# A change to a kernel

A Trainium2 kernel in Tile for eight cores. Each change is traced through the code before it is run; then its result is given, and at the end why.

## The inputs

From the reference program:

~~~python
kernel_name = 'mk_seq_postln_d1_jaxref_r8_2b4ec6'
~~~

The reference program's inputs, by name, type and shape, before any split over the cores:

~~~text
L0_attn_hidden_states: bfloat16 [8, 1024, 128]
L0_attn_q_w: bfloat16 [1024, 128]
L0_attn_k_w: bfloat16 [256, 128]
L0_attn_v_w: bfloat16 [256, 128]
L0_attn_o_w: bfloat16 [128, 1024]
L0_attn_dw_r: bfloat16 [128, 1, 7]
L0_attn_pw_r: bfloat16 [128, 128]
L0_attn_dw_i: bfloat16 [128, 1, 7]
L0_attn_pw_i: bfloat16 [128, 128]
L0_attn_gate_w: bfloat16 [128, 128]
L0_attn_alpha_raw: bfloat16 [1]
L0_ffn_centroid: bfloat16 [8, 128]
L0_ffn_Wg: bfloat16 [8, 128, 342]
L0_ffn_bg: bfloat16 [8, 342]
L0_ffn_W1: bfloat16 [8, 128, 342]
L0_ffn_b1: bfloat16 [8, 342]
L0_ffn_W2: bfloat16 [8, 342, 128]
L0_ffn_b2: bfloat16 [8, 128]
~~~

## The kernel

This version passes the check below.

~~~python
import numpy as np
import ml_dtypes
import concourse.bass as bass
import concourse.tile as tile
from concourse import mybir
F32 = mybir.dt.float32
BF = mybir.dt.bfloat16
FH = mybir.dt.float16
ACT = mybir.ActivationFunctionType
OP = mybir.AluOpType
AX = mybir.AxisListType
CORES = ("core_a", "core_b", "hbm")
EPS = 1e-5
NE, D, HF = 8, 128, 342
NR = 22
HP = 16 * NR
class _Sched:
    LAT = {"PE": 195, "Act": 165, "DVE": 145, "Pool": 140}
    def __init__(self):
        self.t, self.banks = {}, {}
    def add(self, name, eng, dur, deps, emit, prio, bank=None, ready=None):
        self.t[name] = dict(eng=(eng,), dur={eng: dur}, deps=deps, emit=emit, prio=prio, bank=bank, ready=ready, flex=False)
    def flex(self, name, dur, deps, emit, prio):
        self.t[name] = dict(eng=tuple(dur), dur=dur, deps=deps, emit=emit, prio=prio, bank=None, ready=None, flex=True)
    def either(self, name, deps, emit, prio, pair):
        self.flex(name, {"DVE": 335, "Pool": 1107}, deps, emit, prio)
        self.t[name]["pair"] = pair
    def gate(self, k, deps, emit_v, emit_a, emit_m):
        self.t[f"t{k}"] = dict(eng=("DVE", "Act"), dur={"DVE": 663, "Act": 571}, deps=deps, emit=None, prio=50 + k, bank=None, ready=None, flex=False,
                               gate=(k, emit_v, emit_a, emit_m))
    def run(self):
        free = {e: 0 for e in ("PE", "Act", "DVE", "Pool")}
        done, end, log = {}, {}, []
        held = {b: None for b in self.banks}
        todo = dict(self.t)
        now = 0
        while todo:
            started = True
            while started:
                started = False
                for e in ("PE", "Act", "DVE", "Pool"):
                    if free[e] > now:
                        continue
                    best = None
                    for name, t in todo.items():
                        if e not in t["eng"]:
                            continue
                        deps = t["deps"]
                        g = t.get("gate")
                        if g is not None and e == "Act":
                            if free["DVE"] < now + 100 or any(x in todo and all(done.get(d, 1e9) <= now for d in todo[x]["deps"]) for x in self.silus):
                                continue
                            deps = deps[:1]
                        if any(done.get(d, 1e9) > now for d in deps):
                            continue
                        if t["bank"] is not None and not any(self._free(b, held, end, now) for b in held):
                            continue
                        if best is None or t["prio"] < todo[best]["prio"]:
                            best = name
                    if best is None:
                        continue
                    t = todo[best]
                    if t["prio"] >= 45 and any(
                        e in x["eng"] and x["prio"] < 45 and max((done.get(d, 1e9) for d in x["deps"]), default=0) < now + 0.6 * t["dur"][e] for x in todo.values()
                    ):
                        continue
                    todo.pop(best)
                    dur = t["dur"][e]
                    if "pair" in t and e == "DVE":
                        k = int(best[1:])
                        p = f"w{k ^ 1}"
                        if p in todo and all(done.get(d, 1e9) <= now for d in todo[p]["deps"]):
                            todo.pop(p)
                            dur = 602
                            end[p] = now + dur
                            done[p] = now + dur + self.LAT[e]
                            t = dict(t, flex=False, emit=t["pair"])
                    free[e] = now + dur
                    end[best] = now + dur
                    done[best] = now + (t["ready"] or dur) + self.LAT[e]
                    emit = t["emit"]
                    g = t.get("gate")
                    if g is not None:
                        k, ev, ea, em = g
                        if e == "DVE":
                            emit = ev
                            done[f"h{k}"] = done[best]
                        else:
                            emit = ea
                            todo[f"h{k}"] = dict(eng=("DVE", "Pool") if not self.pool_busy(done, todo, now) else ("DVE",), dur={"DVE": 335, "Pool": 1107}, deps=[best, f"s{k}"], emit=em,
                                                 prio=50 + k, bank=None, ready=None, flex=True)
                    if t["flex"]:
                        emit = (lambda f, e_: lambda: f(e_))(emit, e)
                    if t["bank"] is not None:
                        b = next(b for b in held if self._free(b, held, end, now))
                        held[b] = t["bank"]
                        emit = (lambda f, b_: lambda: f(b_))(emit, b)
                    log.append((now, len(log), emit))
                    started = True
            nxt = [v for v in free.values() if v > now] + [v for v in done.values() if v > now] + [v + 150 for v in end.values() if v + 150 > now]
            now = min(nxt)
        for _, _, emit in sorted(log, key=lambda x: x[:2]):
            emit()
    def pool_busy(self, done, todo, now):
        return done.get("WB0", 1e9) <= now
    def _free(self, b, held, end, now):
        need = self.banks[b] if held[b] is None else [held[b]]
        return all(end.get(n, 1e9) + 150 <= now for n in need)
    @property
    def silus(self):
        return [n for n in self.t if n[0] == "s" and n[1:].isdigit()]
def input_shard_spec():
    return {"L0_attn_hidden_states": (CORES, None, None)}
def _tables():
    t = np.arange(64)
    ang = 2 * np.pi * np.outer(np.arange(33), t) / 64
    fr, fi = np.cos(ang), -np.sin(ang)
    low = np.zeros((128, 2, 2, 4))
    high = np.zeros((128, 2, 2, 29))
    for c in range(2):
        rows = slice(64 * c, 64 * c + 64)
        for ri, f in enumerate((fr, fi)):
            low[rows, ri, c, :] = f[:4].T
            high[rows, ri, c, :] = f[4:].T
    low = low.reshape(128, 16)
    low_hi = low.astype(np.float16)
    low_lo = (low - low_hi.astype(np.float64)).astype(np.float16)
    f16 = lambda v: v.astype(np.float16)
    b16 = lambda v: v.astype(ml_dtypes.bfloat16).view(np.float16)
    eye = np.eye(128)
    tab1 = np.concatenate([low_hi, low_lo, f16(high.reshape(128, 116)), b16(eye)], 1)
    wt = np.full(33, 2.0)
    wt[0] = wt[32] = 1.0
    mr = wt[:, None] * np.cos(ang) / 64
    mi = -wt[:, None] * np.sin(ang) / 64
    mi[0] = mi[32] = 0.0
    mhigh = np.zeros((2, 2, 32, 2, 64))
    mlow = np.zeros((2, 16, 4, 16, 64))
    for ri, m in enumerate((mr, mi)):
        for c in range(2):
            mhigh[ri, c, :29, c, :] = 0.5 * m[4:]
        for n in range(16):
            mlow[ri, n, :, n, :] = m[:4]
    tab3 = np.concatenate([mhigh.reshape(128, 128), mlow.reshape(128, 1024)], 1).astype(np.float16)
    n_of = (np.arange(64) // 4)
    left = np.zeros((128, 128))
    right = np.zeros((128, 64))
    for n in range(16):
        left[n] = np.tile(n_of == n, 2)
        right[n] = np.where(n_of > n, -1e30, 0.0)
    tab2 = np.concatenate([f16(eye), b16(left), b16(right)], 1)
    return tab1, tab2, tab3
def kernel(tc, ins, outs):
    nc = tc.nc
    a = {k[len("L0_attn_"):]: v for k, v in ins.items() if k.startswith("L0_attn_")}
    m = {k[len("L0_ffn_"):]: v for k, v in ins.items() if k.startswith("L0_ffn_")}
    out = outs[0]
    tab1_np, tab2_np, tab3_np = _tables()
    tab1_d = nc.inline_tensor(tab1_np, name="tab1_c")
    tab2_d = nc.inline_tensor(tab2_np, name="tab2_c")
    tab3_d = nc.inline_tensor(tab3_np, name="tab3_c")
    with (
        tc.tile_pool(name="c", bufs=1) as cp,
        tc.tile_pool(name="w", bufs=4) as wp,
        tc.tile_pool(name="dr", bufs=1, space=bass.MemoryType.DRAM) as dp,
        tc.tile_pool(name="ps", bufs=1, space=bass.MemoryType.PSUM) as pp,
    ):
        def ct(shape, dt, name):
            return cp.tile(shape, dt, name=name)
        def bank(b, shape, dt, name):
            return pp.tile(shape, dt, name=name, tag=f"b{b}")
        warm = ct([128, 512], BF, "warm")
        nc.vector.memset(warm[:], 0.0)
        wps_ = bank(7, [128, 512], F32, "warmp")
        for _ in range(9):
            nc.tensor.matmul(wps_[:], lhsT=warm[:, 0:128], rhs=warm[:], start=True, stop=True)
        x_sb = ct([128, 8, 128], BF, "x_sb")
        xv = a["hidden_states"].rearrange("o (j p) c -> p (o j) c", p=128)
        tab1 = ct([128, 276], FH, "tab1")
        tab2 = ct([128, 320], FH, "tab2")
        tab3 = ct([128, 1152], FH, "tab3")
        qw = ct([128, 8, 128], BF, "qw")
        kw = ct([128, 2, 128], BF, "kw")
        vw = ct([128, 2, 128], BF, "vw")
        ow = ct([128, 1024], BF, "ow")
        sm = ct([128, 3, 128], BF, "sm")
        dw = ct([128, 2, 7], BF, "dw")
        al = ct([128, 1], BF, "al")
        cen = ct([8, 128], BF, "cen")
        bias = ct([128, 2, NR], BF, "bias")
        wg = ct([128, NE, HP], BF, "wg")
        w1 = ct([128, NE, HP], BF, "w1")
        w2 = ct([128, NR, 128], BF, "w2")
        nc.sync.dma_start(out=x_sb[:, 0:4], in_=xv[:, 0:4])
        nc.scalar.dma_start(out=tab1[:], in_=tab1_d[:, :])
        nc.gpsimd.dma_start(out=dw[:, 0], in_=a["dw_r"].rearrange("c o k -> c (o k)"))
        nc.gpsimd.dma_start(out=dw[:, 1], in_=a["dw_i"].rearrange("c o k -> c (o k)"))
        nc.sync.dma_start(out=x_sb[:, 4:8], in_=xv[:, 4:8])
        nc.scalar.dma_start(out=qw[:], in_=a["q_w"].rearrange("(p i) c -> p i c", i=8))
        nc.sync.dma_start(out=kw[:], in_=a["k_w"].rearrange("(p i) c -> p i c", i=2))
        nc.scalar.dma_start(out=tab2[:], in_=tab2_d[:, :])
        nc.sync.dma_start(out=vw[:], in_=a["v_w"].rearrange("(p i) c -> p i c", i=2))
        nc.gpsimd.dma_start(out=sm[:, 2], in_=a["gate_w"][:, :])
        nc.sync.dma_start(out=sm[:, 0], in_=a["pw_r"][:, :])
        nc.sync.dma_start(out=sm[:, 1], in_=a["pw_i"][:, :])
        nc.sync.dma_start(out=ow[:], in_=a["o_w"][:, :])
        nc.sync.dma_start(out=tab3[:], in_=tab3_d[:, :])
        nc.sync.dma_start(out=al[:], in_=a["alpha_raw"][:].partition_broadcast(128))
        nc.sync.dma_start(out=cen[:], in_=m["centroid"][:, :])
        eyeb, eyeh = tab1[:, 148:276].bitcast(BF), tab2[:, 0:128]
        mleft, mright = tab2[0:16, 128:256].bitcast(BF), tab2[0:16, 256:320].bitcast(BF)
        mhigh = tab3[:, 0:128]
        braw = ct([8, 2, HP], BF, "braw")
        nc.vector.memset(braw[:], 0.0)
        nc.vector.memset(braw[:, 0, HF:HF + 1], 32.0)
        nc.vector.memset(braw[:, 1, HF:HF + 1], 1 / 32)
        for i, k in enumerate(("bg", "b1")):
            nc.sync.dma_start(out=braw[:, i, 0:HF], in_=m[k][:, :])
        nc.vector.memset(w2[:, 12:NR], 0.0)
        nc.vector.memset(wg[:, :, HF:HP], 0.0)
        nc.vector.memset(w1[:, :, HF:HP], 0.0)
        for e0 in (0, 4):
            nc.sync.dma_start(out=wg[:, e0:e0 + 4, 0:HF], in_=m["Wg"][e0:e0 + 4].rearrange("e d h -> d e h"))
            nc.sync.dma_start(out=w1[:, e0:e0 + 4, 0:HF], in_=m["W1"][e0:e0 + 4].rearrange("e d h -> d e h"))
        hb = 15 * NR
        bd = dp.tile([2, NE, HP], BF, name="bd")
        for e in range(NE):
            nc.sync.dma_start(out=w2[16 * e:16 * e + 15].rearrange("q r d -> q (r d)"), in_=m["W2"][e, 0:hb].rearrange("(q r) d -> q (r d)", r=NR))
        w2v = w2[:].rearrange("(e q) r d -> e q r d", q=16)
        nc.sync.dma_start(out=w2v[:, 15, 0:HF - hb], in_=m["W2"][:, hb:HF])
        nc.sync.dma_start(out=w2v[:, 15, HF - hb], in_=m["b2"][:, :])
        xp = ct([128, 2, 16, 35], FH, "xp")
        y = ct([128, 2, 16, 32], FH, "y")
        ones = ct([128, 128], BF, "ones")
        epst = ct([128, 1], F32, "epst")
        nc.gpsimd.memset(xp[:, :, :, 0:6], 0.0)
        nc.gpsimd.memset(y[:, :, :, 29:32], 0.0)
        nc.gpsimd.memset(ones[:], 1.0)
        nc.gpsimd.memset(epst[:], EPS)
        eye2 = ct([128, 128], BF, "eye2")
        eyef = ct([128, 128], F32, "eyef")
        eyen = ct([128, 128], BF, "eyen")
        diag = ct([128, 2, 7, 128], BF, "diag")
        dwf = ct([128, 2, 7], F32, "dwf")
        x16 = ct([128, 2, 8, 8], FH, "x16")
        mean = ct([128, 8, 2, 2, 32], FH, "mean")
        def make_diag(ri):
            nc.gpsimd.tensor_tensor(out=diag[:, ri], in0=eyeb.unsqueeze(1).to_broadcast([128, 7, 128]),
                                    in1=dwf[:, ri].unsqueeze(2).to_broadcast([128, 7, 128]), op=OP.mult)
        def mm(out, lhsT, rhs, start=False, stop=True):
            nc.tensor.matmul(out, lhsT=lhsT, rhs=rhs, start=start, stop=stop, skip_group_check=True)
        ENG = mybir.EngineType
        with tc.manual_schedule(engines={ENG.PE, ENG.Activation, ENG.DVE, ENG.Pool}):
            ind = ct([32, 4, 128], BF, "ind")
            nc.gpsimd.tensor_copy(out=ind[:].rearrange("p j (e q) -> p (j e) q", q=16), in_=eyeb[0:32, 0:32].unsqueeze(2).to_broadcast([32, 32, 16]))
            nc.gpsimd.tensor_copy(out=dwf[:], in_=dw[:])
            make_diag(0)
            nc.vector.tensor_copy(out=eyef[:], in_=eyeb)
            nc.vector.tensor_scalar(out=eye2[:], in0=eyeb, scalar1=2.0, scalar2=None, op0=OP.mult)
            nc.vector.tensor_scalar(out=eyen[:], in0=eyeb, scalar1=-1.0, scalar2=None, op0=OP.mult)
            lowp = bank(6, [128, 8, 2, 8], F32, "lowp")
            for j in range(8):
                mm(lowp[:, j], x_sb[:, j], tab1[:, 0:16], start=(j == 0), stop=False)
                mm(lowp[:, j], x_sb[:, j], tab1[:, 16:32])
            lowv = lowp[:].rearrange("p j r t -> p r j t")
            xlh = ct([128, 2, 8, 8], BF, "xlh")
            xll = ct([128, 2, 8, 8], BF, "xll")
            xlh2 = xlh[:].rearrange("p r j t -> p (r j t)")
            xll2 = xll[:].rearrange("p r j t -> p (r j t)")
            nc.vector.tensor_copy(out=xlh[:], in_=lowv)
            nc.vector.tensor_sub(out=xll[:], in0=lowv, in1=xlh[:])
            qwT = ct([128, 8, 128], BF, "qwT")
            kwT = ct([128, 256], BF, "kwT")
            qwv = qwT[:].rearrange("c a (b q i) -> c i (a b) q", b=2, i=8)
            pk = bank(2, [128, 2, 128], BF, "pt_k")
            pts_q = [bank(half, [128, 4, 128], BF, f"pt_q{half}") for half in range(2)]
            for i in range(4):
                nc.tensor.transpose(pts_q[0][:, i], qw[:, i], eyeb)
            for i in range(2):
                nc.tensor.transpose(pk[:, i], kw[:, i], eyeb)
            for i in range(4):
                nc.tensor.transpose(pts_q[1][:, i], qw[:, 4 + i], eyeb)
            nc.vector.tensor_copy(out=qwv[:, 0:4], in_=pts_q[0][:].rearrange("c i (h q) -> c i h q", q=8))
            nc.scalar.copy(out=kwT[:].rearrange("c (p i) -> c i p", i=2), in_=pk[:])
            nc.scalar.copy(out=qwv[:, 4:8], in_=pts_q[1][:].rearrange("c i (h q) -> c i h q", q=8))
            nc.scalar.copy(out=x16[:], in_=lowv)
            for d2 in range(2):
                nc.gpsimd.tensor_copy(out=mean[:, :, d2], in_=x16[:, 0].rearrange("p j (c k) -> p j c k", c=2)[:, :, :, 0:1].to_broadcast([128, 8, 2, 32]))
            make_diag(1)
            hp = [bank(3 + b, [128, 2, 4, 58], F32, f"hp{b}") for b in range(2)]
            for j in range(8):
                mm(hp[j // 4][:, :, j % 4], x_sb[:, j], tab1[:, 32:148].rearrange("p (r c) -> p r c", r=2), start=(j % 4 == 0))
            for b, eng_copy in enumerate((nc.scalar.copy, nc.vector.tensor_copy)):
                eng_copy(out=xp[:, :, 8 * b:8 * b + 8, 6:35], in_=hp[b][:].rearrange("p r j (c l) -> p r (j c) l", c=2))
            qT = ct([128, 8, 128], F32, "qT")
            kT = ct([128, 4, 128], F32, "kT")
            kp = bank(2, [128, 4, 128], F32, "kp")
            for v in range(4):
                for lohi, xx in enumerate((xlh2, xll2)):
                    for half in range(2):
                        mm(kp[64 * half:64 * half + 64, v], kwT[:, 64 * v:64 * v + 64], xx, start=(v == 0 and lohi == 0), stop=(lohi == 1))
            nc.scalar.copy(out=kT[:], in_=kp[:])
            def q_mm(b):
                qp = bank(1 - b, [128, 4, 128], F32, f"qp{b}")
                for i in range(4):
                    mm(qp[:, i], qwT[:, 4 * b + i], xlh2, start=(i == 0), stop=False)
                    mm(qp[:, i], qwT[:, 4 * b + i], xll2)
                (nc.scalar.copy if b else nc.vector.tensor_copy)(out=qT[:, 4 * b:4 * b + 4], in_=qp[:])
            q_mm(0)
            q_mm(1)
            vwT = ct([128, 256], BF, "vwT")
            smT = ct([128, 3, 128], BF, "smT")
            owT = ct([128, 8, 128], BF, "owT")
            pts = bank(6, [128, 8, 128], BF, "pt_s")
            for i in (2, 0, 1):
                nc.tensor.transpose(pts[:, i], sm[:, i], eyeb)
            for i in range(2):
                nc.tensor.transpose(pts[:, 3 + i], vw[:, i], eyeb)
            nc.vector.tensor_copy(out=smT[:], in_=pts[:, 0:3])
            nc.scalar.copy(out=vwT[:].rearrange("c (p i) -> c i p", i=2), in_=pts[:, 3:5])
            S = [bank((5, 7)[par], [128, 8, 64], F32, f"S{par}") for par in range(2)]
            for par in range(2):
                mm(S[par][:], mleft, mright.unsqueeze(1).to_broadcast([16, 8, 64]), start=True, stop=False)
            for p in range(8):
                for par in range(2):
                    r = slice(64 * par, 64 * par + 64)
                    for ri in range(2):
                        c = slice(64 * ri, 64 * ri + 64)
                        mm(S[par][c, p], qT[r, p, c], kT[r, p // 2, c])
            tg = ct([128, 8, 128], FH, "tg")
            alp = ct([128, 1], F32, "alp")
            v16 = ct([128, 2, 256], FH, "v16")
            nm = [wp.tile([128, 8], BF, name=f"nm{par}", bufs=1) for par in range(2)]
            P = [wp.tile([128, 8, 64], FH, name=f"P{par}", bufs=1) for par in range(2)]
            P16 = [wp.tile([128, 8, 64], FH, name=f"P16{par}", bufs=1) for par in range(2)]
            sme = wp.tile([128, 2, 8], F32, name="sme", bufs=1)
            smr = wp.tile([128, 2, 8], FH, name="smr", bufs=1)
            PT = [ct([128, 4, 128], FH, f"PT{par}") for par in range(2)]
            oT = ct([128, 2, 4, 128], FH, "oT")
            ht = ct([128, 8, 128], FH, "ht")
            A16 = ct([128, 128], FH, "A16")
            cpz, hh, zs = {}, {}, {}
            def gate_mm(b):
                gp = bank((2, 0)[b], [128, 4, 128], F32, f"gp{b}")
                for i in range(4):
                    mm(gp[:, i], mean[:, 4 * b + i].rearrange("p d c l -> p (d c l)"), smT[:, 2], start=(i == 0))
                nc.scalar.activation(out=tg[:, 4 * b:4 * b + 4], in_=gp[:], func=ACT.Tanh, scale=0.5 / 64)
            def conv(b, k0, k1):
                if b not in cpz:
                    cpz[b] = bank((1, 4)[b], [128, 2, 8, 29], F32, f"cp{b}")
                for k in range(k0, k1):
                    ri, j = divmod(k, 7)
                    mm(cpz[b][:, ri], diag[:, ri, j], xp[:, ri, 8 * b:8 * b + 8, j:j + 29], start=(k == 0), stop=(j == 6))
            def gelu(b):
                nc.scalar.activation(out=y[:, :, 8 * b:8 * b + 8, 0:29], in_=cpz[b][:], func=ACT.Gelu)
            def sub_max(par):
                mm(S[par][:], eyeb, nm[par][:].unsqueeze(2).to_broadcast([128, 8, 64]))
                nc.scalar.activation(out=P[par][:], in_=S[par][:], func=ACT.Exp, scale=0.125)
            def transpose_p(par):
                ptp = bank((4, 6)[par], [128, 4, 128], FH, f"ptp{par}")
                for i in range(4):
                    nc.tensor.transpose(ptp[:, i], P16[par][:, 2 * i:2 * i + 2].rearrange("p h k -> p (h k)"), eyeh)
                nc.vector.tensor_copy(out=PT[par][:], in_=ptp[:])
            def hh_mm(b):
                hh[b] = bank((1, 0)[b], [128, 4, 128], F32, f"hh{b}")
                for i in range(4):
                    j = 4 * b + i
                    for ri in range(2):
                        mm(hh[b][64 * ri:64 * ri + 64, i], y[:, ri, 2 * j:2 * j + 2].rearrange("p c l -> p (c l)"), smT[:, ri], start=(i == 0))
            def ht_mul(b):
                nc.vector.scalar_tensor_tensor(out=ht[:, 4 * b:4 * b + 4], in0=tg[:, 4 * b:4 * b + 4], scalar=1.0, in1=hh[b][:], op0=OP.add, op1=OP.mult)
            def z_pre(k):
                zs[k] = bank((3, 5, 4, 1)[k], [128, 2, 128], F32, f"z{k}")
                mm(zs[k][:], eye2[:], x_sb[:, 2 * k:2 * k + 2], start=True, stop=False)
            def z_high(k):
                mm(zs[k][:], mhigh, ht[:, 2 * k:2 * k + 2], stop=False)
            def z_low(k):
                for j in (2 * k, 2 * k + 1):
                    mm(zs[k][:, j % 2], tab3[:, 128 + 128 * j:256 + 128 * j], A16[:])
            for par in range(2):
                nc.vector.tensor_reduce(out=nm[par][:], in_=S[par][:], axis=AX.X, op=OP.max, negate=True)
            gate_mm(0)
            nc.scalar.activation(out=alp[:], in_=al[:], func=ACT.Tanh, scale=0.5)
            vp = bank(4, [128, 2, 256], F32, "vp")
            for ri in range(2):
                for half in range(2):
                    mm(vp[64 * half:64 * half + 64, ri], x16[:, ri].rearrange("p j t -> p (j t)"), vwT[:], start=(ri == 0))
            nc.vector.tensor_copy(out=v16[:], in_=vp[:])
            conv(0, 0, 2)
            sub_max(0)
            conv(0, 2, 4)
            sub_max(1)
            nc.scalar.preload_act_table(ACT.Gelu)
            nc.gpsimd.dma_start(out=bd[:].rearrange("i e h -> e i h"), in_=braw[:])
            nc.gpsimd.tensor_scalar(out=alp[:], in0=alp[:], scalar1=1.0, scalar2=0.5, op0=OP.add, op1=OP.mult)
            nc.gpsimd.dma_start(out=bias[:], in_=bd[:].rearrange("i e (q r) -> (e q) i r", r=NR))
            for par in range(2):
                nc.vector.reduce_sum(out=sme[:, par], in_=P[par][:], axis=AX.X)
            with nc.allow_low_precision(reason="as fine as the fp16 weights"):
                for par in range(2):
                    nc.vector.reciprocal(out=smr[:, par], in_=sme[:, par])
            for par in range(2):
                nc.vector.tensor_tensor(out=P16[par][:], in0=P[par][:], in1=smr[:, par].unsqueeze(2).to_broadcast([128, 8, 64]), op=OP.mult)
            conv(0, 4, 6)
            transpose_p(0)
            conv(0, 6, 8)
            transpose_p(1)
            conv(0, 8, 14)
            gelu(0)
            cT = ct([128, 8], BF, "cT")
            csh = ct([128, 8], BF, "csh")
            csl = ct([128, 8], BF, "csl")
            csq = ct([128, 8], F32, "csq")
            biasf = ct([128, 2, NR], F32, "biasf")
            cps = bank(2, [128, 8], BF, "cps")
            nc.tensor.transpose(cps[:], cen[:], eyeb[0:8, 0:8])
            nc.vector.tensor_scalar(out=cT[:], in0=cps[:], scalar1=-2.0, scalar2=None, op0=OP.mult)
            nc.gpsimd.tensor_tensor(out=csq[:], in0=cT[:], in1=cT[:], op=OP.mult)
            nc.gpsimd.tensor_scalar(out=csq[:], in0=csq[:], scalar1=0.25, scalar2=None, op0=OP.mult)
            nc.gpsimd.tensor_copy(out=csh[:], in_=csq[:])
            nc.gpsimd.tensor_tensor(out=csl[:], in0=csq[:], in1=csh[:], op=OP.subtract)
            nc.gpsimd.tensor_copy(out=biasf[:], in_=bias[:])
            gate_mm(1)
            opb = [bank((5, 7)[a_], [128, 4, 128], F32, f"op{a_}") for a_ in range(2)]
            for v in range(4):
                for ri in range(2):
                    for a_ in range(2):
                        for par in range(2):
                            mm(opb[a_][64 * par:64 * par + 64, v, 64 * ri:64 * ri + 64], v16[64 * a_:64 * a_ + 64, ri, 64 * v:64 * v + 64],
                               PT[par][64 * a_:64 * a_ + 64, v, 64 * ri:64 * ri + 64], start=(v == 0 and ri == 0))
            pto = bank(3, [128, 8, 128], BF, "pt_o")
            for i in range(8):
                nc.tensor.transpose(pto[:, i], ow[:, 128 * i:128 * i + 128], eyeb)
            for half in range(2):
                nc.scalar.copy(out=owT[:, 4 * half:4 * half + 4], in_=pto[:, 4 * half:4 * half + 4])
            nc.scalar.preload_act_table(ACT.Sqrt)
            hh_mm(0)
            Ap = bank(6, [128, 128], F32, "Ap")
            mm(Ap[:], xlh2, eyen[:], start=True, stop=False)
            mm(Ap[:], xll2, eyen[:], stop=False)
            for a_ in range(2):
                (nc.vector.tensor_copy if a_ else nc.scalar.copy)(out=oT[:, a_], in_=opb[a_][:])
                for v in range(4):
                    mm(Ap[:], oT[:, a_, v], owT[:, 2 * v + a_], stop=(a_ == 1 and v == 3))
                if a_ == 0:
                    for k in range(2):
                        z_pre(k)
            ht_mul(0)
            nc.vector.tensor_scalar(out=A16[:], in0=Ap[:], scalar1=alp[:], scalar2=None, op0=OP.mult)
            for k in range(2):
                z_high(k)
            for k in range(2):
                z_low(k)
            conv(1, 0, 14)
            P_, A_, V_, G_ = "PE", "Act", "DVE", "Pool"
            sched = _Sched()
            B1 = 56
            T = sched.add
            dps = bank(2, [128, 512], F32, "dps")
            x32 = ct([128, 8, 128], F32, "x32")
            xT = ct([128, 1024], BF, "xT")
            xlT = ct([128, 1024], BF, "xlT")
            xn = wp.tile([128, 8], F32, name="xn", bufs=1)
            st = ct([128, 8, 6], F32, "st")
            mv = ct([128, 8, 2], F32, "mv")
            rs = ct([128, 8], F32, "rs")
            nb = ct([128, 8], F32, "nb")
            xtps = {}
            def seed(yr, q):
                yi = yr.bitcast(mybir.dt.int32)
                nc.vector.tensor_single_scalar(out=yi, in_=q.bitcast(mybir.dt.int32), scalar=1, op=OP.logical_shift_right)
                nc.vector.tensor_scalar(out=yi, in0=yi, scalar1=-1.0, scalar2=float(0x5F3759DF), op0=OP.mult, op1=OP.add)
            def steps_g(yr, q, t1):
                gp = nc.gpsimd
                for _ in range(2):
                    gp.tensor_tensor(out=t1, in0=yr, in1=yr, op=OP.mult)
                    gp.tensor_tensor(out=t1, in0=t1, in1=q, op=OP.mult)
                    gp.tensor_scalar(out=t1, in0=t1, scalar1=-0.5, scalar2=1.5, op0=OP.mult, op1=OP.add)
                    gp.tensor_tensor(out=yr, in0=yr, in1=t1, op=OP.mult)
            def step_v(yr, q, t1):
                nc.vector.tensor_tensor(out=t1, in0=yr, in1=yr, op=OP.mult)
                nc.vector.scalar_tensor_tensor(out=t1, in0=t1, scalar=-0.5, in1=q, op0=OP.mult, op1=OP.mult)
                nc.vector.scalar_tensor_tensor(out=yr, in0=t1, scalar=1.5, in1=yr, op0=OP.add, op1=OP.mult)
            def newton(pref, yr, q, t1, dep, prio):
                T(pref + "i", V_, 280, [dep], lambda: seed(yr, q), prio)
                T(pref + "k", G_, 2000, [pref + "i"], lambda: steps_g(yr, q, t1), prio)
                return pref + "k"
            def x_norm_v(j):
                nc.vector.tensor_scalar(out=x32[:, j], in0=zs[j // 2][:, j % 2], scalar1=mv[:, j, 0:1], scalar2=rs[:, j:j + 1], op0=OP.subtract, op1=OP.mult)
            def x_norm_a(j):
                nc.scalar.activation(out=x32[:, j], in_=zs[j // 2][:, j % 2], func=ACT.Identity, scale=rs[:, j:j + 1], bias=nb[:, j:j + 1])
            def x_tr(j):
                if j % 4 == 0:
                    xtps[j // 4] = bank((7, 0)[j // 4], [128, 512], F32, f"xtp{j // 4}")
                nc.tensor.transpose(xtps[j // 4][:, 128 * (j % 4):128 * (j % 4) + 128], x32[:, j], eyef[:])
            ve1 = ct([128, 4], F32, "ve1")
            tn1 = ct([128, 4], F32, "tn1")
            def seed1():
                nc.vector.tensor_scalar(out=ve1[:], in0=mv[:, 4:8, 1], scalar1=EPS, scalar2=None, op0=OP.add)
                seed(rs[:, 4:8], ve1[:])
            T("lg", A_, 1283, ["sq0"], lambda: nc.scalar.preload_act_table(ACT.Gelu), 20)
            T("ge", A_, 438, ["lg"], lambda: gelu(1), 20)
            T("ls", A_, 1283, ["ge"], lambda: nc.scalar.preload_act_table(ACT.Silu), 20)
            T("hh", P_, 350, ["ge"], lambda: hh_mm(1), 20)
            T("ht", V_, 602, ["hh"], lambda: ht_mul(1), B1)
            for k in (2, 3):
                T(f"z{k}", P_, 400, ["ht"], lambda k=k: [f(k) for f in (z_pre, z_high, z_low)], 20)
            for j in range(8):
                p = 0 if j < 4 else B1
                T(f"bn{j}", V_, 198, [f"z{j // 2}"] if j > 3 else [], lambda j=j: nc.vector.bn_stats(out=st[:, j], in_=zs[j // 2][:, j % 2]), p)
                T(f"ag{j}", V_, 77, [f"bn{j}"], lambda j=j: nc.vector.bn_aggr(out=mv[:, j], in_=st[:, j]), p + 1)
            T("sq0", A_, 193, [f"ag{j}" for j in range(4)], lambda: nc.scalar.activation(out=rs[:, 0:4], in_=mv[:, 0:4, 1], func=ACT.Sqrt, bias=epst[:]), 0)
            T("rc0", V_, 94, ["sq0"], lambda: nc.vector.reciprocal(out=rs[:, 0:4], in_=rs[:, 0:4]), 1)
            T("sd1", V_, 480, [f"ag{j}" for j in range(4, 8)], seed1, B1 + 1)
            T("rc1", G_, 2000, ["sd1"], lambda: steps_g(rs[:, 4:8], ve1[:], tn1[:]), B1)
            for b in range(2):
                jj = slice(4 * b, 4 * b + 4)
                d = f"rc{b}"
                if b:
                    T("nb1", G_, 160, [d], lambda jj=jj: nc.gpsimd.tensor_tensor(out=nb[:, jj], in0=mv[:, jj, 0], in1=rs[:, jj], op=OP.mult), B1)
                    T("nc1", G_, 160, ["nb1"], lambda jj=jj: nc.gpsimd.tensor_scalar(out=nb[:, jj], in0=nb[:, jj], scalar1=-1.0, scalar2=None, op0=OP.mult), B1)
                p = B1 if b else 4
                T(f"xa{b}", G_, 160, [d], lambda jj=jj: nc.gpsimd.tensor_tensor(out=xn[:, jj], in0=rs[:, jj], in1=rs[:, jj], op=OP.mult), p)
                T(f"xb{b}", G_, 160, [f"xa{b}"], lambda jj=jj: nc.gpsimd.tensor_tensor(out=xn[:, jj], in0=xn[:, jj], in1=mv[:, jj, 1], op=OP.mult), p)
                T(f"xn{b}", G_, 160, [f"xb{b}"], lambda jj=jj: nc.gpsimd.tensor_scalar(out=xn[:, jj], in0=xn[:, jj], scalar1=128.0, scalar2=None, op0=OP.mult), p)
                for i in range(4):
                    j = 4 * b + i
                    if b == 0:
                        T(f"no{j}", V_, 319, [d], lambda j=j: x_norm_v(j), 3)
                    else:
                        sched.flex(f"no{j}", {V_: 319, A_: 344}, ["nc1"], lambda e, j=j: (x_norm_a if e == A_ else x_norm_v)(j), B1)
                    T(f"tr{j}", P_, 131, [f"no{j}"], lambda j=j: x_tr(j), 3)
                T(f"xT{b}", A_, 478, [f"tr{j}" for j in range(4 * b, 4 * b + 4)], lambda b=b: nc.scalar.copy(out=xT[:, 512 * b:512 * b + 512], in_=xtps[b][:]), B1 if b else 3)
            T("xl0", V_, 602, ["xT0"], lambda: nc.vector.tensor_tensor(out=xlT[:, 0:512], in0=xtps[0][:], in1=xT[:, 0:512], op=OP.subtract), 4)
            T("xl1", V_, 602, ["xT1"], lambda: nc.vector.tensor_tensor(out=xlT[:, 512:1024], in0=xtps[1][:], in1=xT[:, 512:1024], op=OP.subtract), 60)
            WB = ct([128, 1024], BF, "WB")
            def route(b, prio):
                def rt(shape, name, dt=F32):
                    return wp.tile([128, 4] + shape, dt, name=f"{name}{b}", bufs=1)
                d2t, top, q2, g1, g2 = rt([8], "d2t"), rt([8], "top"), rt([2], "q2"), rt([8], "g1"), rt([8], "g2")
                qr, t1, df, we = rt([2], "qr"), rt([2], "t1"), rt([], "df"), rt([8], "we", BF)
                wts = ct([32, 128], BF, f"wts{b}")
                jj = slice(4 * b, 4 * b + 4)
                n = lambda s_: f"{s_}{b}"
                tiles = {}
                def dist_mm():
                    dp_ = dps if b == 0 else bank(2, [128, 512], F32, "dps1")
                    dpv = tiles["d"] = dp_[:, 0:32].rearrange("p (j e) -> p j e", j=4)
                    mm(dpv, ones[:], csh[:].unsqueeze(1).to_broadcast([128, 4, 8]), start=True, stop=False)
                    mm(dpv, ones[:], csl[:].unsqueeze(1).to_broadcast([128, 4, 8]), stop=False)
                    for i in range(4):
                        j = 4 * b + i
                        mm(dpv[:, i], xT[:, 128 * j:128 * j + 128], cT[:], stop=False)
                        mm(dpv[:, i], xlT[:, 128 * j:128 * j + 128], cT[:])
                def select():
                    nc.vector.tensor_tensor(out=d2t[:], in0=tiles["d"], in1=xn[:, jj].unsqueeze(2).to_broadcast([128, 4, 8]), op=OP.add)
                    for j in range(4):
                        nc.vector.max(out=top[:, j], in_=d2t[:, j])
                    nc.vector.tensor_scalar(out=q2[:], in0=top[:, :, 0:2], scalar1=1e-12, scalar2=None, op0=OP.max)
                mask = [
                    lambda: nc.vector.tensor_tensor(out=g2[:], in0=d2t[:], in1=top[:, :, 1:2].to_broadcast([128, 4, 8]), op=OP.is_ge),
                    lambda: nc.vector.tensor_tensor(out=g1[:], in0=d2t[:], in1=top[:, :, 0:1].to_broadcast([128, 4, 8]), op=OP.is_ge),
                    lambda: nc.vector.tensor_scalar(out=g2[:], in0=g2[:], scalar1=0.5, scalar2=None, op0=OP.mult),
                    lambda: nc.vector.tensor_tensor(out=g1[:], in0=g1[:], in1=g2[:], op=OP.subtract),
                ]
                def masks():
                    for f in mask:
                        f()
                def root_v():
                    mask[0]()
                    seed(qr[:], q2[:])
                    mask[1]()
                    step_v(qr[:], q2[:], t1[:])
                    mask[2]()
                    step_v(qr[:], q2[:], t1[:])
                    mask[3]()
                    nc.vector.tensor_tensor(out=q2[:], in0=q2[:], in1=qr[:], op=OP.mult)
                    nc.vector.tensor_tensor(out=df[:], in0=q2[:, :, 0], in1=q2[:, :, 1], op=OP.subtract)
                def weigh():
                    nc.vector.tensor_tensor(out=g1[:], in0=g1[:], in1=df[:].unsqueeze(2).to_broadcast([128, 4, 8]), op=OP.mult)
                    nc.vector.tensor_tensor(out=we[:], in0=g1[:], in1=g2[:], op=OP.add)
                def turn():
                    tiles["w"] = bank(2, [32, 128], BF, n("wtp"))
                    nc.tensor.transpose(tiles["w"][:], we[:].rearrange("p j e -> p (j e)"), eyeb)
                def spread():
                    tiles["s"] = bank(2, [128, 4, 128], F32, n("wps"))
                    for i in range(4):
                        mm(tiles["s"][:, i], ind[:, i], wts[:], start=(i == 0))
                T(n("di"), P_, 300, [n("xl")] + (["WB0"] if b else []), dist_mm, prio)
                T(n("se"), V_, 750, [n("di"), n("xn")], select, prio)
                if b == 0:
                    T(n("df"), V_, 2050, [n("se")], root_v, prio - 1)
                    ready = [n("th")]
                else:
                    d = newton(n("r"), qr[:], q2[:], t1[:], n("se"), prio)
                    T(n("ma"), V_, 480, [n("se")], masks, prio + 1)
                    T(n("mq"), G_, 160, [d], lambda: nc.gpsimd.tensor_tensor(out=q2[:], in0=q2[:], in1=qr[:], op=OP.mult), prio)
                    T(n("df"), G_, 160, [n("mq")], lambda: nc.gpsimd.tensor_tensor(out=df[:], in0=q2[:, :, 0], in1=q2[:, :, 1], op=OP.subtract), prio)
                    ready = [n("th"), n("ma")]
                T(n("th"), A_, 97, [n("df")], lambda: nc.scalar.activation(out=df[:], in_=df[:], func=ACT.Tanh, scale=0.5), prio)
                T(n("we"), V_, 310, ready, weigh, prio)
                T(n("wt"), P_, 175, [n("we")], turn, prio)
                T(n("ws"), V_, 131, [n("wt")], lambda: nc.vector.tensor_copy(out=wts[:], in_=tiles["w"][:]), prio)
                T(n("wp"), P_, 373, [n("ws")], spread, prio)
                T(n("WB"), A_, 478, [n("wp")], lambda: nc.scalar.copy(out=WB[:, 512 * b:512 * b + 512], in_=tiles["s"][:].rearrange("p i t -> p (i t)")), prio)
            route(0, 5)
            route(1, 60)
            wgf = wg[:].rearrange("p e (q r) -> p r (e q)", r=NR)
            w1f = w1[:].rearrange("p e (q r) -> p r (e q)", r=NR)
            NU = 2 * NR
            tok = [slice(512 * hf, 512 * hf + 512) for hf in range(2)]
            gt, ut, st_, hs, ubs, os_ = {}, {}, {}, {}, {}, {}
            def four(o, src, rhs, start=False, stop=False):
                v = src.rearrange("k (p i) -> k p i", i=4)
                for i in range(4):
                    mm(o[:, i], v[:, :, i], rhs, start=(start and i == 0), stop=stop)
            def o_begin(hf):
                os_[hf] = bank((6, 2)[hf], [128, 4, 128], F32, f"o{hf}")
                four(os_[hf], xT[:, tok[hf]], eyeb, start=True)
            def up(k, which, b):
                hf, r = divmod(k, NR)
                t = bank(b, [128, 512], F32, "gu"[which])
                if which == 0 and 0 < k < 8:
                    mm(t[:, 0:256], wgf[:, r], xT[:, 0:256], start=True)
                mm(t[:], (wgf, w1f)[which][:, r], xT[:, tok[hf]], start=True)
                (gt, ut)[which][k] = t
            def silu(k):
                st_[k] = wp.tile([128, 512], BF, name="s", bufs=10)
                nc.scalar.activation(out=st_[k][:], in_=gt[k][:], func=ACT.Silu, bias=biasf[:, 0, k % NR:k % NR + 1])
            pairs = {}
            def h_tile(k):
                if k // 2 not in pairs:
                    pairs[k // 2] = wp.tile([128, 2, 512], BF, name="h", bufs=17)
                return pairs[k // 2][:, k % 2]
            def gate_v(k):
                hs[k] = h_tile(k)
                nc.vector.scalar_tensor_tensor(out=hs[k], in0=ut[k][:], scalar=biasf[:, 1, k % NR:k % NR + 1], in1=st_[k][:], op0=OP.add, op1=OP.mult)
            def gate_a(k):
                ubs[k] = wp.tile([128, 512], BF, name="ub", bufs=10)
                nc.scalar.activation(out=ubs[k][:], in_=ut[k][:], func=ACT.Identity, bias=biasf[:, 1, k % NR:k % NR + 1])
            def gate_m(k, eng):
                hs[k] = h_tile(k)
                eng.tensor_tensor(out=hs[k], in0=ubs[k][:], in1=st_[k][:], op=OP.mult)
            def weight(k, eng):
                eng.tensor_tensor(out=hs[k], in0=hs[k], in1=WB[:, tok[k // NR]], op=OP.mult)
            def weight2(k):
                h2 = pairs[k // 2]
                nc.vector.tensor_tensor(out=h2[:], in0=h2[:], in1=WB[:, tok[k // NR]].unsqueeze(1).to_broadcast([128, 2, 512]), op=OP.mult)
            T("ob0", P_, 264, ["xT0"], lambda: o_begin(0), 55)
            T("ob1", P_, 264, ["xT1", "WB1"], lambda: o_begin(1), 900)
            eng_of = {V_: nc.vector, G_: nc.gpsimd}
            sched.banks = {3: ["no0", "no1"], 5: ["no2", "no3"], 7: ["xl0"], 4: ["no4", "no5"], 1: ["no6", "no7"], 0: ["xl1"]}
            for k in range(NU):
                hf, r = divmod(k, NR)
                T(f"g{k}", P_, 263 + (131 if 0 < k < 8 else 0), [f"xT{hf}"], lambda b, k=k: up(k, 0, b), 50 + k, bank=f"s{k}")
                T(f"u{k}", P_, 263, [f"g{k}"], lambda b, k=k: up(k, 1, b), 50 + k, bank=f"t{k}")
                T(f"s{k}", A_, 571, [f"g{k}", "ls"], lambda k=k: silu(k), 50 + k)
                sched.gate(k, [f"u{k}", f"s{k}"], lambda k=k: gate_v(k), lambda k=k: gate_a(k), lambda e, k=k: gate_m(k, eng_of[e]))
                sched.either(f"w{k}", [f"h{k}", f"WB{hf}"], lambda e, k=k: weight(k, eng_of[e]), (74 + k / 100 if hf == 0 else 300 + k), pair=lambda k=k: weight2(k))
                T(f"d{k}", P_, 264, [f"w{k}", f"ob{hf}"], lambda k=k, hf=hf, r=r: four(os_[hf], hs[k], w2[:, r]), 80 + k / 100 if hf == 0 else 400 + k)
            yo0 = ct([128, 4, 128], BF, "yo0")
            st2 = ct([128, 8, 6], F32, "st2")
            mv2 = ct([128, 8, 2], F32, "mv2")
            ve2 = ct([128, 4], F32, "ve2")
            rs2 = ct([128, 8], F32, "rs2")
            t12 = ct([128, 4], F32, "t12")
            def y_norm(yo, i, j):
                nc.vector.tensor_scalar(out=yo[:, i], in0=os_[j // 4][:, j % 4], scalar1=mv2[:, j, 0:1], scalar2=rs2[:, j:j + 1], op0=OP.subtract, op1=OP.mult)
            nb2 = ct([128, 4], F32, "nb2")
            def y_norm_a(yo, i, j):
                nc.scalar.activation(out=yo[:, i], in_=os_[j // 4][:, j % 4], func=ACT.Identity, scale=rs2[:, j:j + 1], bias=nb2[:, j:j + 1])
            done0 = [f"d{k}" for k in range(NR)]
            def stats2():
                for j in range(4):
                    nc.vector.bn_stats(out=st2[:, j], in_=os_[0][:, j])
                for j in range(4):
                    nc.vector.bn_aggr(out=mv2[:, j], in_=st2[:, j])
            def seed2():
                nc.vector.tensor_scalar(out=ve2[:], in0=mv2[:, 0:4, 1], scalar1=EPS, scalar2=None, op0=OP.add)
                seed(rs2[:, 0:4], ve2[:])
            def root2():
                steps_g(rs2[:, 0:4], ve2[:], t12[:])
                nc.gpsimd.tensor_tensor(out=nb2[:], in0=mv2[:, 0:4, 0], in1=rs2[:, 0:4], op=OP.mult)
                nc.gpsimd.tensor_scalar(out=nb2[:], in0=nb2[:], scalar1=-1.0, scalar2=None, op0=OP.mult)
            T("cn", V_, 1150, done0, stats2, 49)
            T("cs", V_, 480, ["cn"], seed2, 49)
            T("nd2", G_, 2550, ["cs"], root2, 49)
            T("yo0", A_, 4 * 344, ["nd2"], lambda: [y_norm_a(yo0, j, j) for j in range(4)], 49)
            def send(i, yo):
                inc = cc.remote_dma_broadcast_einops(evs[i][:], yo[:].rearrange("p i c -> p (i c)"), remote_sem=cc.sems[i], repeat="R p f -> S p R f")
                cc.wait_inc(cc.sems[i], inc, acquire=[evs[i][:]])
            def store(i, hf, i0, i1):
                nc.sync.dma_start(out=out[:, tok[hf], :].rearrange("r (p i) c -> p r i c", i=4)[:, :, i0:i1], in_=evs[i][:].rearrange("p r (i c) -> p r i c", c=128))
            def send0():
                send(0, yo0)
                store(0, 0, 0, 4)
            T("sh0", G_, 200, ["yo0"], send0, 49)
            evs = [ct([128, 8, 128 * n], BF, f"ev{i}") for i, n in enumerate((4, 2, 2))]
            with tc.collective(replica_groups=[list(range(8))], shared_outs=[e[:] for e in evs], sems=3) as cc:
                sched.run()
                def stats(js):
                    for j in js:
                        nc.vector.bn_stats(out=st2[:, j], in_=os_[1][:, j - 4])
                def root(js):
                    for j in js:
                        nc.vector.bn_aggr(out=mv2[:, j], in_=st2[:, j])
                    jj = slice(js[0], js[-1] + 1)
                    nc.scalar.activation(out=rs2[:, jj], in_=mv2[:, jj, 1], func=ACT.Sqrt, bias=epst[:])
                def finish(js, i):
                    jj = slice(js[0], js[-1] + 1)
                    nc.vector.reciprocal(out=rs2[:, jj], in_=rs2[:, jj])
                    yo = ct([128, 2, 128], BF, f"yo1{i}")
                    for n, j in enumerate(js):
                        y_norm(yo, n, j)
                    send(i, yo)
                    store(i, 1, js[0] - 4, js[-1] - 3)
                stats((4, 5))
                root((4, 5))
                stats((6, 7))
                finish((4, 5), 1)
                root((6, 7))
                finish((6, 7), 2)
~~~

## The check

Each version is built for the chip and then run in the instruction-level simulator with its race detector on. The run must end, and the outputs must be finite and agree with the reference within bounds. A version can fail by a data race, a semaphore race, a deadlock, NaN or inf, wrong values, a read of memory that it has not written, or a refusal by the build. The simulator fills memory that was never written with NaN and refuses most reads of bytes that still belong to an earlier tile. Tile gives a tile its slot at its first write; tiles of one tag take their slots in the order in which the code first writes them, while other ready work may be reordered; a deadlock over slots is found when the kernel is built.

## Change 1, to the kernel above

~~~diff
--- before.py
+++ after.py
@@ -334,7 +334,7 @@
             P = [wp.tile([128, 8, 64], FH, name=f"P{par}", bufs=1) for par in range(2)]
             P16 = [wp.tile([128, 8, 64], FH, name=f"P16{par}", bufs=1) for par in range(2)]
             sme = wp.tile([128, 2, 8], F32, name="sme", bufs=1)
-            smr = wp.tile([128, 2, 8], FH, name="smr", bufs=1)
+            smr = wp.tile([128, 2, 8], F32, name="smr", bufs=1)
             PT = [ct([128, 4, 128], FH, f"PT{par}") for par in range(2)]
             oT = ct([128, 2, 4, 128], FH, "oT")
             ht = ct([128, 8, 128], FH, "ht")
@@ -357,12 +357,12 @@
                 mm(S[par][:], eyeb, nm[par][:].unsqueeze(2).to_broadcast([128, 8, 64]))
                 nc.scalar.activation(out=P[par][:], in_=S[par][:], func=ACT.Exp, scale=0.125)
             def transpose_p(par):
-                ptp = bank((4, 6)[par], [128, 4, 128], FH, f"ptp{par}")
+                ptp = bank((5, 7)[par], [128, 4, 128], FH, f"ptp{par}")
                 for i in range(4):
                     nc.tensor.transpose(ptp[:, i], P16[par][:, 2 * i:2 * i + 2].rearrange("p h k -> p (h k)"), eyeh)
                 nc.vector.tensor_copy(out=PT[par][:], in_=ptp[:])
             def hh_mm(b):
-                hh[b] = bank((1, 0)[b], [128, 4, 128], F32, f"hh{b}")
+                hh[b] = bank((1, 3)[b], [128, 4, 128], F32, f"hh{b}")
                 for i in range(4):
                     j = 4 * b + i
                     for ri in range(2):
@@ -370,7 +370,7 @@
             def ht_mul(b):
                 nc.vector.scalar_tensor_tensor(out=ht[:, 4 * b:4 * b + 4], in0=tg[:, 4 * b:4 * b + 4], scalar=1.0, in1=hh[b][:], op0=OP.add, op1=OP.mult)
             def z_pre(k):
-                zs[k] = bank((3, 5, 4, 1)[k], [128, 2, 128], F32, f"z{k}")
+                zs[k] = bank((0, 6, 4, 1)[k], [128, 2, 128], F32, f"z{k}")
                 mm(zs[k][:], eye2[:], x_sb[:, 2 * k:2 * k + 2], start=True, stop=False)
             def z_high(k):
                 mm(zs[k][:], mhigh, ht[:, 2 * k:2 * k + 2], stop=False)
@@ -394,19 +394,15 @@
             nc.gpsimd.dma_start(out=bd[:].rearrange("i e h -> e i h"), in_=braw[:])
             nc.gpsimd.tensor_scalar(out=alp[:], in0=alp[:], scalar1=1.0, scalar2=0.5, op0=OP.add, op1=OP.mult)
             nc.gpsimd.dma_start(out=bias[:], in_=bd[:].rearrange("i e (q r) -> (e q) i r", r=NR))
+            conv(0, 4, 14)
+            gelu(0)
             for par in range(2):
                 nc.vector.reduce_sum(out=sme[:, par], in_=P[par][:], axis=AX.X)
-            with nc.allow_low_precision(reason="as fine as the fp16 weights"):
-                for par in range(2):
-                    nc.vector.reciprocal(out=smr[:, par], in_=sme[:, par])
-            for par in range(2):
-                nc.vector.tensor_tensor(out=P16[par][:], in0=P[par][:], in1=smr[:, par].unsqueeze(2).to_broadcast([128, 8, 64]), op=OP.mult)
-            conv(0, 4, 6)
-            transpose_p(0)
-            conv(0, 6, 8)
-            transpose_p(1)
-            conv(0, 8, 14)
-            gelu(0)
+                nc.vector.reciprocal(out=smr[:, par], in_=sme[:, par])
+                (nc.vector if par else nc.gpsimd).tensor_tensor(out=P16[par][:], in0=P[par][:], in1=smr[:, par].unsqueeze(2).to_broadcast([128, 8, 64]), op=OP.mult)
+            pto = bank(3, [128, 8, 128], BF, "pt_o")
+            for i in range(8):
+                nc.tensor.transpose(pto[:, i], ow[:, 128 * i:128 * i + 128], eyeb)
             cT = ct([128, 8], BF, "cT")
             csh = ct([128, 8], BF, "csh")
             csl = ct([128, 8], BF, "csl")
@@ -415,12 +411,20 @@
             cps = bank(2, [128, 8], BF, "cps")
             nc.tensor.transpose(cps[:], cen[:], eyeb[0:8, 0:8])
             nc.vector.tensor_scalar(out=cT[:], in0=cps[:], scalar1=-2.0, scalar2=None, op0=OP.mult)
+            gate_mm(1)
+            for half in range(2):
+                nc.scalar.copy(out=owT[:, 4 * half:4 * half + 4], in_=pto[:, 4 * half:4 * half + 4])
+            conv(1, 0, 2)
+            transpose_p(0)
+            hh_mm(0)
+            transpose_p(1)
+            ht_mul(0)
+            conv(1, 2, 6)
             nc.gpsimd.tensor_tensor(out=csq[:], in0=cT[:], in1=cT[:], op=OP.mult)
             nc.gpsimd.tensor_scalar(out=csq[:], in0=csq[:], scalar1=0.25, scalar2=None, op0=OP.mult)
             nc.gpsimd.tensor_copy(out=csh[:], in_=csq[:])
             nc.gpsimd.tensor_tensor(out=csl[:], in0=csq[:], in1=csh[:], op=OP.subtract)
             nc.gpsimd.tensor_copy(out=biasf[:], in_=bias[:])
-            gate_mm(1)
             opb = [bank((5, 7)[a_], [128, 4, 128], F32, f"op{a_}") for a_ in range(2)]
             for v in range(4):
                 for ri in range(2):
@@ -428,30 +432,25 @@
                         for par in range(2):
                             mm(opb[a_][64 * par:64 * par + 64, v, 64 * ri:64 * ri + 64], v16[64 * a_:64 * a_ + 64, ri, 64 * v:64 * v + 64],
                                PT[par][64 * a_:64 * a_ + 64, v, 64 * ri:64 * ri + 64], start=(v == 0 and ri == 0))
-            pto = bank(3, [128, 8, 128], BF, "pt_o")
-            for i in range(8):
-                nc.tensor.transpose(pto[:, i], ow[:, 128 * i:128 * i + 128], eyeb)
-            for half in range(2):
-                nc.scalar.copy(out=owT[:, 4 * half:4 * half + 4], in_=pto[:, 4 * half:4 * half + 4])
-            nc.scalar.preload_act_table(ACT.Sqrt)
-            hh_mm(0)
-            Ap = bank(6, [128, 128], F32, "Ap")
+            nc.scalar.copy(out=oT[:, 0], in_=opb[0][:])
+            nc.vector.tensor_copy(out=oT[:, 1], in_=opb[1][:])
+            Ap = bank(2, [128, 128], F32, "Ap")
             mm(Ap[:], xlh2, eyen[:], start=True, stop=False)
             mm(Ap[:], xll2, eyen[:], stop=False)
+            for k in range(2):
+                z_pre(k)
+            for k in range(2):
+                z_high(k)
             for a_ in range(2):
-                (nc.vector.tensor_copy if a_ else nc.scalar.copy)(out=oT[:, a_], in_=opb[a_][:])
                 for v in range(4):
                     mm(Ap[:], oT[:, a_, v], owT[:, 2 * v + a_], stop=(a_ == 1 and v == 3))
-                if a_ == 0:
-                    for k in range(2):
-                        z_pre(k)
-            ht_mul(0)
             nc.vector.tensor_scalar(out=A16[:], in0=Ap[:], scalar1=alp[:], scalar2=None, op0=OP.mult)
-            for k in range(2):
-                z_high(k)
+            conv(1, 6, 11)
             for k in range(2):
                 z_low(k)
-            conv(1, 0, 14)
+            conv(1, 11, 14)
+            gelu(1)
+            nc.scalar.preload_act_table(ACT.Sqrt)
             P_, A_, V_, G_ = "PE", "Act", "DVE", "Pool"
             sched = _Sched()
             B1 = 56
@@ -491,17 +490,15 @@
                 nc.scalar.activation(out=x32[:, j], in_=zs[j // 2][:, j % 2], func=ACT.Identity, scale=rs[:, j:j + 1], bias=nb[:, j:j + 1])
             def x_tr(j):
                 if j % 4 == 0:
-                    xtps[j // 4] = bank((7, 0)[j // 4], [128, 512], F32, f"xtp{j // 4}")
+                    xtps[j // 4] = bank((7, 3)[j // 4], [128, 512], F32, f"xtp{j // 4}")
                 nc.tensor.transpose(xtps[j // 4][:, 128 * (j % 4):128 * (j % 4) + 128], x32[:, j], eyef[:])
             ve1 = ct([128, 4], F32, "ve1")
             tn1 = ct([128, 4], F32, "tn1")
             def seed1():
                 nc.vector.tensor_scalar(out=ve1[:], in0=mv[:, 4:8, 1], scalar1=EPS, scalar2=None, op0=OP.add)
                 seed(rs[:, 4:8], ve1[:])
-            T("lg", A_, 1283, ["sq0"], lambda: nc.scalar.preload_act_table(ACT.Gelu), 20)
-            T("ge", A_, 438, ["lg"], lambda: gelu(1), 20)
-            T("ls", A_, 1283, ["ge"], lambda: nc.scalar.preload_act_table(ACT.Silu), 20)
-            T("hh", P_, 350, ["ge"], lambda: hh_mm(1), 20)
+            T("ls", A_, 1283, ["sq0"], lambda: nc.scalar.preload_act_table(ACT.Silu), 20)
+            T("hh", P_, 350, [], lambda: hh_mm(1), 20)
             T("ht", V_, 602, ["hh"], lambda: ht_mul(1), B1)
             for k in (2, 3):
                 T(f"z{k}", P_, 400, ["ht"], lambda k=k: [f(k) for f in (z_pre, z_high, z_low)], 20)
@@ -615,7 +612,7 @@
                 for i in range(4):
                     mm(o[:, i], v[:, :, i], rhs, start=(start and i == 0), stop=stop)
             def o_begin(hf):
-                os_[hf] = bank((6, 2)[hf], [128, 4, 128], F32, f"o{hf}")
+                os_[hf] = bank((5, 2)[hf], [128, 4, 128], F32, f"o{hf}")
                 four(os_[hf], xT[:, tok[hf]], eyeb, start=True)
             def up(k, which, b):
                 hf, r = divmod(k, NR)
@@ -649,7 +646,7 @@
             T("ob0", P_, 264, ["xT0"], lambda: o_begin(0), 55)
             T("ob1", P_, 264, ["xT1", "WB1"], lambda: o_begin(1), 900)
             eng_of = {V_: nc.vector, G_: nc.gpsimd}
-            sched.banks = {3: ["no0", "no1"], 5: ["no2", "no3"], 7: ["xl0"], 4: ["no4", "no5"], 1: ["no6", "no7"], 0: ["xl1"]}
+            sched.banks = {0: ["no0", "no1"], 6: ["no2", "no3"], 7: ["xl0"], 4: ["no4", "no5"], 1: ["no6", "no7"], 3: ["xl1"]}
             for k in range(NU):
                 hf, r = divmod(k, NR)
                 T(f"g{k}", P_, 263 + (131 if 0 < k < 8 else 0), [f"xT{hf}"], lambda b, k=k: up(k, 0, b), 50 + k, bank=f"s{k}")
~~~

### Trace

1. The hunks, in order.
- `smr` goes from FH to F32, [128,2,8].
- `ptp{par}` moves from banks (4,6) to (5,7); `hh{b}` from (1,0) to (1,3); `z{k}` from (3,5,4,1) to (0,6,4,1).
- `conv(0, 4, 14)` and `gelu(0)` precede the softmax sums; the `allow_low_precision` block goes; the par 0 normalisation runs on Pool; the `pto` transposes (bank 3) move up.
- `gate_mm(1)` (bank 0), the `owT` copies, `conv(1, 0, 2)` (bank 4), both transposes, `hh_mm(0)`, `ht_mul(0)` and `conv(1, 2, 6)` precede the `csq` work.
- `Ap` moves from bank 6 to bank 2; `z_pre`, `z_high` and `z_low` are rearranged; `conv(1)` is split; `gelu(1)` moves ahead of the scheduler, and the Sqrt preload now follows it.
- `xtp1` moves from bank 0 to 3, `o0` from 6 to 5; tasks "lg" and "ge" go; "ls" depends on "sq0", "hh" on nothing; `sched.banks` is re-keyed.

2. `smr` dtype and the removed context. `nc.vector.reciprocal(out=smr[:, par], in_=sme[:, par])` now has an F32 input and an F32 output, so nothing low-precision is left for the context to permit. `reduce_sum` also writes F32 `sme`. The product takes FH `P`, F32 `smr` and gives FH `P16`. Growth is 32 bytes per partition, so no space sum is called for.

3. Is Pool legal for `P16[0]`? The Trainium skill's PSUM page says GpSimd cannot touch PSUM. `P[0]`, `smr` and `P16[0]` are all SBUF tiles of `wp`. `P[0]` comes from Exp in `sub_max(0)` and `smr[:,0]` from DVE one line before; both are written earlier under those names. On Pool the neighbours are the `bias` DMA before and `csq` after; neither shares bytes with it.

4. Banks 5 and 7. Bank 5 holds `S0`, `ptp0`, `op0`, `o0`. The last access of `S0` is the Exp in `sub_max(0)`, emitted before `transpose_p(0)`; the sums read `P`, not `S`. `ptp0` is read by the copy into `PT[0]` inside `transpose_p`, and `opb` is first written after both calls. `op0` is read by `nc.scalar.copy(out=oT[:, 0], ...)`; `o0` waits for "xT0" in the scheduler, well after. Bank 7 holds `warmp`, `S1`, `ptp1`, `op1`, `xtp0`; `op1` is read by DVE into `oT[:, 1]` and `xtp0` starts at "tr0". Each successor's first write follows its predecessor's last read in code order, so slots turn over forwards.

5. Banks 0 and 1. Bank 0: `pt_q0`, `qp1`, `gp1`, `z0`. `gp1` is read by the Tanh inside `gate_mm(1)`; `z_pre(0)` comes after the `opb` copies. Bank 1: `pt_q1`, `qp0`, `cp0`, `hh0`, `z3`. `cp0` needs all 14 taps and `gelu(0)`: `conv(0,0,2)`, `(2,4)`, `(4,14)` cover k = 0..13 once, with start at k=0 only. `hh_mm(0)` follows `gelu(0)`, and `ht_mul(0)` reads `hh0` before "z3" is emitted.

6. Up to the scheduler's first `dist_mm`, bank 2 now holds `pt_k`, `kp`, `gp0`, `cps`, `Ap`, `dps`. Does `Ap` overwrite `cps` early? The only reader of `cps` is the `cT` tensor_scalar, emitted ahead of `gate_mm(1)`. `Ap` is read into `A16` before the scheduler, where `dist_mm` first writes `dps`. The earlier `dps` allocation call takes no slot before that write.

7. Banks 3, 4, 6. Bank 3: `hp0` is copied to `xp`, then `pto` is copied to `owT`, then `hh1` is read by "ht", then `xtp1` begins at "tr4". "tr4" needs "no4", which needs "nc1", "nb1", "rc1", "sd1", "ag4".."ag7", and through "bn4" the "z2" task and "ht". So `hh1` is finished first. Bank 4: `hp1`, `vp` (read into `v16`), `cp1`, `z2`; `gelu(1)` precedes `z_pre(2)`. Bank 6: `lowp`, `pt_s` (read into `smT` and `vwT`), `z1`, all in order.

8. Accumulation bits. `z0` and `z1` are open groups while `Ap` and `conv(1)` run. The PSUM page says a first matmul clears its whole bank in the quadrants written. The open groups lie in 0, 6, 2 and 4, so none clears another's bits. `z_pre(0)` starts over [128,2,128], then `z_high` and two `z_low` matmuls for j=0 and 1 add. `conv(1)` runs 0..2, 2..6, 6..11, 11..14: every k once, k=7 beginning the second half on clear bits. `opb` after the 2-byte transposes starts anew at v=0, ri=0 in each 64-partition half.

9. Data order of the moved blocks. `hh_mm(0)` reads `y[:, ri, 0:8]`, written by `gelu(0)` with columns 29:32 memset. `ht_mul(0)` reads `tg[:, 0:4]` from `gate_mm(0)`. `z_high` for k=0,1 reads `ht[:, 0:4]`. `z_low` reads `A16`, emitted above it. `Ap` for a_=0 and 1 reads `oT` copied just before. Code order satisfies all of these, so for these data no engine queue waits on a later instruction of its own.

10. Activation tables. Between the Gelu preload and Sqrt come `gelu(0)`, the Tanh of `gate_mm(1)`, copies and `gelu(1)`. Tanh under Gelu stood in the old order too, but the skill says a missing function gives garbage; it also says the back end puts a load before each activation that needs one. Sqrt is loaded after `gelu(1)`, then "sq0", then "ls" for Silu, on which every "s{k}" depends. The order holds.

11. Scheduler with "hh" having no deps. `any(...)` over an empty list is false, so it starts on PE at 0, done at 350+195=545. "ht" is a DVE task of priority 56 and may be held while bn/ag work is near; those pending items have finite times, so `nxt` is not empty. "z2" and "z3" follow.

12. `sched.banks`: bank 0 waits "no0","no1" (z0); 6 waits "no2","no3" (z1); 7 waits "xl0"; 4 "no4","no5" (z2); 1 "no6","no7" (z3); 3 "xl1" (xtp1). "xl0" itself needs "xT0", the other `xtp0` reader. Banks 2 and 5 serve routing and outputs and are absent from the dictionary. Eight banks, no overlap.

13. Do the rings "s" (10), "ub" (10) and "h" (17 pairs) overflow under new timing? Silus can start some 1.7 µs sooner relative to `WB0`, about three more 571 ns gates. First-half weights at priority 74 outrank gates from k=25, and d at 80 outranks g from k=31. The eighteenth pair begins at k=34, by which point about five early pairs must be drained; route 0 takes several µs while silus take 571 each, so the early weights precede it. The exact simulated schedule cannot be run by hand, so a small slot risk stays.

14. Weighing. No bank, dtype or order fault was found. The riskiest new access is `hh1` followed by `xtp1` in bank 3, closed by "tr4" depending through "nc1" and "z2" on "ht". Second is ring occupancy under the shifted schedule. The forecast is a pass.

Verdict before the run: it passes the check (chance of passing: 86 in 100).

### Result

The version passed the check.

## Why change 1 passed

A near version deadlocked:

~~~text
concourse.bass_interp.DeadlockException: Deadlock detected!
Tile ptp0_428 (needed by I-429, InstMatmult from kernel.py::362) is waiting for a slot of tag 'b4' of pool 'ps' (bufs=1); all of that tag's slots are held by cp1_425.
If the tiles on a line above must be live at the same time, raise bufs= for their tag or give some of them another tag.
Core 0, ins I-430, InstMatmult from kernel.py::362 deadlocked waiting for instruction I-429, InstMatmult from kernel.py::362 to start in instruction I-430
Core 0, ins I-431, InstMatmult from kernel.py::362 deadlocked waiting for instruction I-429, InstMatmult from kernel.py::362 to start in instruction I-431
[cut]
~~~

From that version to this one:

~~~diff
--- before.py
+++ after.py
@@ -358,5 +358,5 @@
                 nc.scalar.activation(out=P[par][:], in_=S[par][:], func=ACT.Exp, scale=0.125)
             def transpose_p(par):
-                ptp = bank((4, 6)[par], [128, 4, 128], FH, f"ptp{par}")
+                ptp = bank((5, 7)[par], [128, 4, 128], FH, f"ptp{par}")
                 for i in range(4):
                     nc.tensor.transpose(ptp[:, i], P16[par][:, 2 * i:2 * i + 2].rearrange("p h k -> p (h k)"), eyeh)
~~~

The place most easily broken is the bank that `transpose_p` takes while the accumulation of `conv(1)` is open, with two of its 14 taps issued. `conv(1, 0, 2)` now stands before `transpose_p(0)`, and its first matmul gives `cp1` the single slot of tag `b4`. `cp1` is read only by `gelu(1)`, after `conv(1, 11, 14)`, so it stays live past both transposes.

The near version kept `ptp = bank((4, 6)[par], ...)`. Its message names exactly that: `ptp0_428` waits for a slot of tag 'b4', held by `cp1_425`. The rest follows from the code: `PT[0]` feeds `opb`, and `gelu(1)` must wait for the last taps, which PE issues after the blocked transpose. So the slot never comes free.

Here `ptp = bank((5, 7)[par], ...)` puts the transposes where `S0` and `S1` were. Their last readers are the Exp activations in `sub_max`, emitted earlier; the sums read `P`. `op0` and `op1` take those banks only after the copies into `PT`. The rule, from the task's statement of Tile and the message: with `bufs=1` a tile's slot must be released by accesses that do not depend on the next tile of that tag.

On a chip. No chip run of this version is shown, and a pass in the simulator leaves that open.

The trace in hindsight. The forecast was right. Step 4 decided it: it closes banks 5 and 7 with the Exp readers of `S` and the `PT` copies. Step 7 gives bank 4 as `cp1` then `z2`, but does not say that `cp1` is open across both transposes, which is the risk the bank move answers.

Step 13 has one false count: at k=34 it wants "about five early pairs" drained. The ring has 17 slots for 22 pairs, so the eighteenth pair, at k=34, needs only one early pair drained; five are needed only for the twenty-second, at k=42. Its priorities are right: the lower number goes first, so gate 25 at 75 is the first gate that yields to all first-half weights (74.00 to 74.21). Its ring estimate was a guess; the passing build settles that no slot deadlock occurs there.

To carry over. When a matmul group is started earlier and finished later, list every single-slot PSUM tile first written between its first matmul and its last reader, and check that none uses the same tag.
